# A change to a kernel

A Trainium2 kernel in raw Bass. Each change is traced through the code before it is run; then its result is given, and at the end why.

## The inputs

From the reference program:

~~~python
kernel_name = 'mk_gnn_preln_d1_gnn_r8_870089'
_drawn_inputs = setup_inputs
def setup_inputs(seed: int=0):
    np.random.seed(seed)
    _w = jnp.asarray
    def _rec_inputs():
        import jax
        import jax.numpy as jnp
        _gk = jax.random.key(seed)
        x = -0.000202 + 1 * jax.random.normal(jax.random.fold_in(_gk, 1), (6250, 128), jnp.float32)
        src = jax.random.randint(jax.random.fold_in(_gk, 2), (200000,), 0, 6250, jnp.int32)
        dst = jnp.minimum((6250 * jax.random.uniform(jax.random.fold_in(_gk, 3), (200000,)) ** 2.0).astype(jnp.int32), 49999)
        _o = jnp.argsort(dst, stable=True)
        src = src[_o]
        dst = dst[_o]
        edge_type_30 = jax.random.randint(jax.random.fold_in(_gk, 12), (200000,), 0, 30, jnp.int32)
        return (x, src, dst, edge_type_30)
    x, src, dst, edge_type_30 = _rec_inputs()
    def _L0_gnn_setup():
        import jax, jax.numpy as jnp
        import numpy as np
        N_NODES = 6250
        N_EDGES = 75000
        D_IN = 128
        D_OUT = 128
        NUM_REL = 10
        key = jax.random.key(seed)
        k_x, k_ei, k_et, k_w, k_b = jax.random.split(key, 5)
        x = jax.random.normal(k_x, (N_NODES, D_IN), dtype=jnp.float32)
        edge_index = jax.random.randint(k_ei, (2, N_EDGES), 0, N_NODES, dtype=jnp.int64)
        edge_types = jax.random.randint(k_et, (N_EDGES,), 0, 3 * NUM_REL, dtype=jnp.int64)
        bound = 1.0 / np.sqrt(D_IN)
        W = jax.random.uniform(k_w, (3, D_IN, D_OUT), minval=-bound, maxval=bound, dtype=jnp.float32)
        b = jax.random.uniform(k_b, (3, D_OUT), minval=-bound, maxval=bound, dtype=jnp.float32)
        return {'x': x, 'edge_index': edge_index, 'edge_types': edge_types, 'W': W, 'b': b}
    _L0_gnn_all = _L0_gnn_setup()
    _L0_gnn_in = {k: v for k, v in _L0_gnn_all.items() if k in ('W', 'b')}
    del _L0_gnn_all
    return {'x': x, 'src': src, 'dst': dst, 'edge_type_30': edge_type_30, 'L0_gnn_W': _L0_gnn_in['W'], 'L0_gnn_b': _L0_gnn_in['b']}
def setup_inputs(seed=0):
    import zlib
    import numpy as np
    out = dict(_drawn_inputs(seed))
    spreads = {}
    factors = {'L0_gnn_b': 3.052}
    for name, (base, spread) in spreads.items():
        noise = np.random.default_rng([zlib.crc32(name.encode()), seed]).standard_normal(out[name].shape)
        drawn = base * np.exp(spread * noise) if base else spread * noise
        out[name] = jnp.asarray(drawn.astype(out[name].dtype))
    for name, factor in factors.items():
        out[name] = (out[name] * factor).astype(out[name].dtype)
    return out
~~~

## The kernel

This version passes the check below. Lines that stand in the diff are not repeated here, as marked.

~~~python
from contextlib import ExitStack
import concourse.bass as bass
from concourse import mybir
F32 = mybir.dt.float32
BF16 = mybir.dt.bfloat16
I32 = mybir.dt.int32
ALU = mybir.AluOpType
ACT = mybir.ActivationFunctionType
# ... lines 9 to 15 stand in the diff
def kernel_body(
    nc: bass.Bass,
    x: bass.AP,
    src: bass.AP,
    dst: bass.AP,
    edge_type: bass.AP,
    W: bass.AP,
    b: bass.AP,
    out: bass.AP,
):
    N, D = x.shape
    E = src.shape[0]
    R = W.shape[0]
    RD = R * D
    BLOCKS = -(-N // P)
    NPAD = BLOCKS * P
    LAST_ROWS = N - (BLOCKS - 1) * P
    TILES = -(-E // P)
# ... lines 34 to 54 stand in the diff
            return ctx.enter_context(nc.psum_tensor(name, shape, dt))
# ... lines 56 to 66 stand in the diff
        w_sb = sb("w_sb", [P, R, D], F32)
        b3 = sb("b3", [3, RD], F32)
        b_rest = sb("b_rest", [3, RD], F32)
        b_part = sb("b_part", [3, 3, RD], BF16)
        b_sum = sb("b_sum", [3, RD], F32)
        b_split = sb("b_split", [3, RD], BF16)
        ones3 = sb("ones3", [3, P], BF16)
        ident = sb("ident", [P, P], F32)
        src_rows = sb("src_rows", [P, SLABS, P], I32)
# ... lines 76 to 86 stand in the diff
        edge_ends = sb("edge_ends", [1, 2, NG], F32)
        ends_int = sb("ends_int", [1, 2, NG], I32)
        win_ends = sb("win_ends", [1, 2, NG], I32)
        win_count = sb("win_count", [1, NG], F32)
        extras = sb("extras", [1, NG], F32)
        extras_upto = sb("extras_upto", [1, NG], F32)
# ... lines 93 to 99 stand in the diff
        deg = sb("deg", [P, BLOCKS], F32)
        rdeg = sb("rdeg", [P, BLOCKS], F32)
        ps_t = [ps(f"ps_t{i}", [P, P]) for i in range(2)]
        ps_y = [ps(f"ps_y{i}", [P, RD]) for i in range(2)]
        ps_e = [ps(f"ps_e{i}", [P, TPP * P]) for i in range(2)]
        ps_first = [bank[:, 0:DA] for bank in (ps_y[0], ps_y[1], ps_e[0])]
# ... lines 106 to 111 stand in the diff
        ident_made = sem("ident_made")
        iota_made = sem("iota_made")
        rows_made = sem("rows_made")
        rows_turned = sem("rows_turned")
        rows_copied = sem("rows_copied")
        b_steps = sem("b_steps")
        ends_made = sem("ends_made")
        stats_made = sem("stats_made")
        mv_made = sem("mv_made")
        var_made = sem("var_made")
        std_made = sem("std_made")
        rstd_made = sem("rstd_made")
        centred = sem("centred")
        turned = sem("turned")
        relu_made = sem("relu_made")
        projected = sem("projected")
        y_copied = sem("y_copied")
        y_stored = [sem(f"y_stored{i}") for i in range(YBUF)]
        edges_turned = sem("edges_turned")
        edges_copied = sem("edges_copied")
        ends_turned = sem("ends_turned")
        ends_reduced = sem("ends_reduced")
        plan_steps = sem("plan_steps")
        plan_made = sem("plan_made")
        ones_set = sem("ones_set")
        sums_zeroed = sem("sums_zeroed")
        gathered = [sem(f"gathered{i}") for i in range(RING)]
        tail_gathered = sem("tail_gathered")
        groups_begun = sem("groups_begun")
        idx_copied = sem("idx_copied")
        slots_free = sem("slots_free")
        first_added = sem("first_added")
        extra_added = sem("extra_added")
        onehot_made = sem("onehot_made")
        first_summed = sem("first_summed")
        extra_made = sem("extra_made")
        extra_summed = sem("extra_summed")
        rdeg_made = sem("rdeg_made")
        mean_made = sem("mean_made")
        mean_scaled = sem("mean_scaled")
        result_made = sem("result_made")
        result_stored = sem("result_stored")
        block = ctx.enter_context(nc.Block())
        x_blocks = x[0:(BLOCKS - 1) * P, :].rearrange("(w p) f -> p w f", p=P)
# ... lines 156 to 164 stand in the diff
            last = dram[E - LAST_EDGES:E].rearrange("(a e) -> a e", a=1)
            eng.dma_start(sb_rows[REST_TILES:REST_TILES + 1, FULL_SLABS, 0:LAST_EDGES], last).then_inc(landed, 16)
            if twice:
                eng.dma_start(sb_rows[REST_TILES:REST_TILES + 1, FULL_SLABS, LAST_EDGES:2 * LAST_EDGES],
                              last).then_inc(landed, 16)
# ... lines 170 to 188 stand in the diff
                    y_stored[w % YBUF], 16)
            for c in range(CH):
                sp.wait_ge(result_made, c + 1)
                w0, w1 = c * XCH, (c + 1) * XCH
                if c < CH - 1:
                    sp.dma_start(out_blocks[:, w0:w1, :], x_sb[:, w0:w1, :]).then_inc(result_stored, 16)
                else:
                    sp.dma_start(out_blocks[:, w0:w1 - 1, :], x_sb[:, w0:w1 - 1, :]).then_inc(result_stored, 16)
                    sp.dma_start(out[N - LAST_ROWS:N, :], x_sb[0:LAST_ROWS, w1 - 1, :]).then_inc(result_stored, 16)
# ... lines 198 to 230 stand in the diff
        def _(act):
# ... lines 232 to 261 stand in the diff
                for w in range(c * XCH + DVE_SHARE, (c + 1) * XCH):
                    last = act.activation(sums[:, w, 0:D], sums[:, w, 0:D], ACT.Relu, scale=rdeg[:, w:w + 1])
                last.then_inc(mean_made, 1)
        @block.tensor
        def _(pe):
            pe.wait_ge(ident_made, 2)
            def turn(rows, turned_sem, copied_sem):
                for k in range(SLABS_E):
                    if k >= 2:
                        pe.wait_ge(copied_sem, k - 1)
                    for i in range(min(TPP, SLABS - k * TPP)):
                        last = pe.transpose(ps_e[k % 2][:, i * P:(i + 1) * P], rows[:, k * TPP + i, :], ident[:, :])
                    last.then_inc(turned_sem, 1)
            def turn_ends():
                for m, ends in enumerate((tile_min, tile_max)):
                    for k in range(SLABS_E):
                        n = m * SLABS_E + k
                        if n < 2:
                            pe.wait_ge(edges_copied, SLABS_E)
                        else:
                            pe.wait_ge(ends_reduced, n - 1)
                        for i in range(min(TPP, SLABS - k * TPP)):
# ... lines 284 to 292 stand in the diff
                    pe.transpose(ps_t[w % 2][:, :], normed[:, w % NBUF, :], ident[:, :]).then_inc(turned, 1)
                if w >= 1:
# ... lines 295 to 315 stand in the diff
                    last = pe.matmul(to, onehots[0:rows, j, :], msg[0:rows, slot, j, :],
                                     start=(j == 0), stop=(j == tiles - 1))
                return last
# ... lines 319 to 325 stand in the diff
                    with pe.Fori(1, count) as i:
                        pe.wait_ge(extra_made, before + i)
# ... lines 328 to 378 stand in the diff
                                  ALU.is_ge).then_inc(rows_made, 1)
                dve.wait_ge(rows_made, 1)
                dve.scalar_tensor_tensor(out=rel_rows[:, :, :], in0=type_rows[:, :, :], scalar=float(REL_EDGE),
                                         in1=rel_rows[:, :, :], op0=ALU.is_ge, op1=ALU.add).then_inc(rows_made, 1)
                dve.wait_ge(rows_made, 2)
                dve.scalar_tensor_tensor(out=row_rows[:, :, :], in0=rel_rows[:, :, :], scalar=float(NPAD),
                                         in1=src_rows[:, :, :], op0=ALU.mult, op1=ALU.add).then_inc(rows_made, 1)
            def copy_turned(to, turned_sem, copied_sem):
                for k in range(SLABS_E):
                    k0 = k * TPP * P
                    n = min(TPP * P, SLABS * P - k0)
                    dve.wait_ge(turned_sem, k + 1)
                    dve.tensor_copy(to[:, k0:k0 + n], ps_e[k % 2][:, 0:n]).then_inc(copied_sem, 1)
            def tile_ends():
                dve.wait_ge(dst_landed, 16 * 4)
                dve.tensor_copy(dstf_rows[:, :, :], dst_rows[:, :, :]).then_inc(ends_made, 1)
# ... lines 395 to 404 stand in the diff
                if c == ROWS_AT:
                    copy_turned(row_idx, rows_turned, rows_copied)
                if c == DST_AT - 1:
# ... lines 408 to 425 stand in the diff
                dve.wait_ge(plan_steps, plan_count[0])
            plan_count = [0]
            dve.wait_ge(ends_reduced, 2 * SLABS_E)
            step(dve.tensor_scalar(ends_int[:, :, :], edge_ends[:, :, :], 0.0, float(N - 1), ALU.max, ALU.min))
            step(dve.tensor_scalar(win_ends[:, :, :], ends_int[:, :, :], P.bit_length() - 1, None,
                                   ALU.logical_shift_right))
            step(dve.tensor_tensor(extras[:, :], win_ends[:, 1, :], win_ends[:, 0, :], ALU.subtract))
            step(dve.memset(zeros1[:, :], 0.0))
            step(dve.tensor_tensor_scan(extras_upto[:, :], extras[:, :], zeros1[:, :], 0.0, ALU.add, ALU.add))
            step(dve.tensor_copy(plan[:, :, 0], win_ends[:, 0, :]))
            step(dve.tensor_scalar(plan[:, :, 1], extras[:, :], 1.0, None, ALU.add))
            step(dve.tensor_tensor(plan[:, :, 2], extras_upto[:, :], extras[:, :], ALU.subtract))
            dve.sem_inc(plan_made, 1)
            def load_first(g):
                return dve.value_load(plan[0:1, bass.ds(g, 1), 0:1], min_val=0, max_val=BLOCKS - 1)
            def one_hots(to, g, w, made):
                dve.tensor_tensor(
                    to, dst_col[:, bass.ds(g * GROUP, GROUP)].unsqueeze(2).to_broadcast([P, GROUP, P]),
                    iota[:, bass.ds(w * P, P)].unsqueeze(1).to_broadcast([P, GROUP, P]),
                    ALU.is_equal).then_inc(made, 1)
            def add(bank, w, added):
                where = sums[:, bass.ds(w, 1), :].rearrange("p a f -> p (a f)")
                dve.tensor_tensor(where, where, bank, ALU.add).then_inc(added, 1)
            def add_windows(g, slot):
# ... lines 450 to 456 stand in the diff
                        w = nc.s_assert_within(first + i, 0, BLOCKS - 1, skip_runtime_bounds_check_because=
                                               "the plan's windows end at the last one: the dst behind it are clamped")
                        one_hots(onehot_x[:, :, :], g, w, extra_made)
                        dve.wait_ge(extra_summed, before + i)
# ... lines 461 to 473 stand in the diff
            add_windows(GROUPS, 0)
            dve.wait_ge(first_added, NG)
            dve.tensor_scalar(deg[:, :], sums[:, :, D], 1.0, None, ALU.max).then_inc(rdeg_made, 1)
            dve.wait_ge(rdeg_made, 1)
            dve.reciprocal(rdeg[:, :], deg[:, :]).then_inc(rdeg_made, 1)
            dve.wait_ge(rdeg_made, 2)
            for c in range(CH):
                w0, w1 = c * XCH, (c + 1) * XCH
                for w in range(w0, w0 + DVE_SHARE):
                    dve.tensor_scalar(sums[:, w, 0:D], sums[:, w, 0:D], rdeg[:, w:w + 1], 0.0,
                                      ALU.mult, ALU.max).then_inc(mean_scaled, 1)
                dve.wait_ge(mean_scaled, (c + 1) * DVE_SHARE)
                dve.wait_ge(mean_made, c + 1)
                dve.tensor_tensor(x_sb[:, w0:w1, :], sums[:, w0:w1, 0:D],
                                  x_sb[:, w0:w1, :], ALU.add).then_inc(result_made, 1)
_INS = ['x', 'src', 'dst', 'edge_type_30', 'L0_gnn_W', 'L0_gnn_b']
_OUTS = [((6250, 128), 'float32')]
def kernel(**inputs):
    import numpy as _np
    import concourse.bacc as _bacc
    from concourse import mybir as _mybir
    from concourse.bass_utils import run_bass_kernel_spmd as _run
    nc = _bacc.Bacc("TRN2", target_bir_lowering=False, num_devices=1)
    arrays, args = {}, []
    for name in _INS:
        a = _np.ascontiguousarray(inputs[name])
        arrays[f"in_{name}_dram"] = a
        args.append(nc.dram_tensor(f"in_{name}_dram", a.shape, _mybir.dt.from_np(a.dtype), kind="ExternalInput").ap())
    for i, (shape, dtype) in enumerate(_OUTS):
        dt = _mybir.dt.from_np(_np.dtype(dtype))
        args.append(nc.dram_tensor(f"out_{i}_dram", shape, dt, kind="ExternalOutput").ap())
    kernel_body(nc, *args)
    r = _run(nc, [arrays], core_ids=[0])
    got = tuple(r.results[0][f"out_{i}_dram"] for i in range(len(_OUTS)))
    return got[0]
~~~

## The check

Each version is built for the chip and then run in the instruction-level simulator with its race detector on. The run must end, and the outputs must be finite and agree with the reference within bounds. A version can fail by a data race, a semaphore race, a deadlock, NaN or inf, wrong values, a read of memory that it has not written, or a refusal by the build. The simulator fills memory that was never written with NaN and refuses most reads of bytes that still belong to an earlier tile.

## Change 1, to the kernel above

~~~diff
--- before.py
+++ after.py
@@ -9,7 +9,8 @@
 AX_X = mybir.AxisListType.X
 P = 128
 GROUP = 8
-RING = 3
+RING = 13
+EARLY = 7
 REL_EDGE = 10
 EPS = 1e-5
 YBUF = 4
@@ -34,21 +35,34 @@
     LAST_EDGES = E - (TILES - 1) * P
     GROUPS = TILES // GROUP
     TAIL = TILES - GROUPS * GROUP
-    assert GROUPS % RING == 0 and 0 < TAIL < GROUP and D == P
+    assert GROUPS % RING == 0 and 0 < TAIL < GROUP and D == P and EARLY < RING
+    EARLY_TILES = EARLY * GROUP
+    assert EARLY_TILES <= P
+    ALL = BLOCKS + EARLY_TILES
     SLABS = -(-TILES // P)
     FULL_SLABS = TILES // P
     REST_TILES = TILES - FULL_SLABS * P - 1
     DA = D + 1
     NBUF = 8
-    ROWS_AT, DST_AT = 2, 5
+    ROWS_AT, DST_AT, ENDS_AT = 3, 5, 6
     DVE_SHARE = 2
     TPP = 4
     XCH = 7
     SLABS_E = -(-SLABS // TPP)
     assert BLOCKS % XCH == 0
     CH = BLOCKS // XCH
+    CHUNKS = [(c * XCH, (c + 1) * XCH) for c in range(CH)]
+    CHUNKS += [(BLOCKS + e * GROUP, BLOCKS + (e + 1) * GROUP) for e in range(EARLY)]
+    LAG = 4
     table = nc.dram_tensor("node_table", (R * NPAD, D), F32, kind="Internal").ap()
     with ExitStack() as ctx:
+        SETS = 3
+        def set_of(slot):
+            return SETS - 1 if slot % RING == RING - 1 else slot % RING % 2
+        def rows_of(w):
+            if w < BLOCKS:
+                return x_sb[:, w, :]
+            return msg[:, (w - BLOCKS) // GROUP, (w - BLOCKS) % GROUP, 0:D]
         def sb(name, shape, dt):
             return ctx.enter_context(nc.sbuf_tensor(name, shape, dt))
         def ps(name, shape, dt=F32):
@@ -56,11 +70,11 @@
         def sem(name):
             return ctx.enter_context(nc.semaphore(name))
         x_sb = sb("x_sb", [P, BLOCKS, D], F32)
-        stats = sb("stats", [P, BLOCKS, 6], F32)
-        mv = sb("mv", [P, BLOCKS, 2], F32)
-        var_eps = sb("var_eps", [P, BLOCKS], F32)
-        std = sb("std", [P, BLOCKS], F32)
-        rstd = sb("rstd", [P, BLOCKS], F32)
+        stats = sb("stats", [P, ALL, 6], F32)
+        mv = sb("mv", [P, ALL, 2], F32)
+        var_eps = sb("var_eps", [P, ALL], F32)
+        std = sb("std", [P, ALL], F32)
+        rstd = sb("rstd", [P, ALL], F32)
         normed = sb("normed", [P, NBUF, D], F32)
         hT = sb("hT", [P, 2, P], F32)
         y_sb = sb("y_sb", [P, YBUF, RD], F32)
@@ -76,11 +90,16 @@
         dst_rows = sb("dst_rows", [P, SLABS, P], I32)
         type_rows = sb("type_rows", [P, SLABS, P], I32)
         rel_rows = sb("rel_rows", [P, SLABS, P], F32)
-        row_rows = sb("row_rows", [P, SLABS, P], F32)
-        dstf_rows = sb("dstf_rows", [P, SLABS, P], F32)
-        row_idx = sb("row_idx", [P, SLABS * P], I32)
+        row_rows = rel_rows
+        first_src = sb("first_src", [P, P], F32)
+        first_type = sb("first_type", [P, P], F32)
+        early_idx = sb("early_idx", [P, EARLY_TILES], I32)
+        over = sb("over", [P, 2, EARLY_TILES], F32)
+        of_rel = sb("of_rel", [P, R, EARLY_TILES], F32)
         idx_ring = sb("idx_ring", [P, RING, GROUP], I32)
-        dst_col = sb("dst_col", [P, SLABS * P], F32)
+        dstf_rows = type_rows[:, :, :].bitcast(F32)
+        row_idx = src_rows[:, :, :].rearrange("p s e -> p (s e)")
+        dst_col = dst_rows[:, :, :].rearrange("p s e -> p (s e)").bitcast(F32)
         tile_min = sb("tile_min", [P, SLABS], F32)
         tile_max = sb("tile_max", [P, SLABS], F32)
         NG = GROUPS + 1
@@ -93,7 +112,7 @@
         zeros1 = sb("zeros1", [1, NG], F32)
         plan = sb("plan", [1, NG, 3], I32)
         iota = sb("iota", [P, NPAD], F32)
-        onehot = sb("onehot", [P, RING, GROUP, P], F32)
+        onehot = sb("onehot", [P, SETS, GROUP, P], F32)
         onehot_x = sb("onehot_x", [P, GROUP, P], F32)
         msg = sb("msg", [P, RING, GROUP, DA], F32)
         sums = sb("sums", [P, BLOCKS, DA], F32)
@@ -106,6 +125,17 @@
         ps_x = ps("ps_x", [P, DA])
         x_landed = [sem(f"x_landed{c}") for c in range(CH)]
         pads_set = sem("pads_set")
+        first_landed = sem("first_landed")
+        first_made = sem("first_made")
+        first_turned = sem("first_turned")
+        early_idx_made = sem("early_idx_made")
+        over_made = sem("over_made")
+        of_rel_made = sem("of_rel_made")
+        early_landed = [sem(f"early_landed{e}") for e in range(EARLY)]
+        early_part = sem("early_part")
+        early_added = sem("early_added")
+        early_chosen = sem("early_chosen")
+        iota_seeded = sem("iota_seeded")
         rows_landed = sem("rows_landed")
         dst_landed = sem("dst_landed")
         consts_landed = sem("consts_landed")
@@ -156,9 +186,9 @@
         out_blocks = out[0:(BLOCKS - 1) * P, :].rearrange("(w p) f -> p w f", p=P)
         table_rows = table.rearrange("(g w p) f -> w p g f", g=R, p=P)
         PADS = 4
-        def edge_loads(eng, sb_rows, dram, twice, landed):
-            eng.dma_start(sb_rows[:, 0:FULL_SLABS, :],
-                          dram[0:FULL_SLABS * P * P].rearrange("(s p e) -> p s e", p=P, e=P)).then_inc(landed, 16)
+        def edge_loads(eng, sb_rows, dram, s0, twice, landed):
+            eng.dma_start(sb_rows[:, s0:FULL_SLABS, :],
+                          dram[s0 * P * P:FULL_SLABS * P * P].rearrange("(s p e) -> p s e", p=P, e=P)).then_inc(landed, 16)
             rest = FULL_SLABS * P * P
             eng.dma_start(sb_rows[0:REST_TILES, FULL_SLABS, :],
                           dram[rest:rest + REST_TILES * P].rearrange("(p e) -> p e", e=P)).then_inc(landed, 16)
@@ -170,19 +200,21 @@
         assert 2 * LAST_EDGES == P
         @block.sync
         def _(sp):
-            sp.wait_ge(pads_set, PADS)
+            for rows, dram in ((src_rows, src), (type_rows, edge_type)):
+                sp.dma_start(rows[:, 0, :], dram[0:P * P].rearrange("(p e) -> p e", e=P)).then_inc(first_landed, 16)
             for c in range(CH):
-                w0, w1 = c * XCH, (c + 1) * XCH
+                w0, w1 = CHUNKS[c]
                 if c < CH - 1:
                     sp.dma_start(x_sb[:, w0:w1, :], x_blocks[:, w0:w1, :]).then_inc(x_landed[c], 16)
                 else:
                     sp.dma_start(x_sb[:, w0:w1 - 1, :], x_blocks[:, w0:w1 - 1, :]).then_inc(x_landed[c], 16)
                     sp.dma_start(x_sb[0:LAST_ROWS, w1 - 1, :], x[N - LAST_ROWS:N, :]).then_inc(x_landed[c], 16)
                 if c == 1:
-                    edge_loads(sp, type_rows, edge_type, False, rows_landed)
-                    edge_loads(sp, src_rows, src, False, rows_landed)
+                    sp.wait_ge(pads_set, PADS)
+                    edge_loads(sp, type_rows, edge_type, 1, False, rows_landed)
+                    edge_loads(sp, src_rows, src, 1, False, rows_landed)
                 if c == 3:
-                    edge_loads(sp, dst_rows, dst, True, dst_landed)
+                    edge_loads(sp, dst_rows, dst, 0, True, dst_landed)
             for w in range(BLOCKS):
                 sp.wait_ge(y_copied, w + 1)
                 sp.dma_start(table_rows[w], y_sb[:, w % YBUF, :].rearrange("p (g f) -> p g f", g=R)).then_inc(
@@ -198,33 +230,40 @@
             sp.wait_ge(result_stored, 16 * (CH + 1))
         @block.gpsimd
         def _(pool):
-            pool.memset(x_sb[:, BLOCKS - 1, :], 0.0).then_inc(pads_set, 1)
-            for rows in (src_rows, dst_rows, type_rows):
-                pool.memset(rows[:, FULL_SLABS, :], 0).then_inc(pads_set, 1)
             pool.memset(ident[:, :], 0.0).then_inc(ident_made, 1)
             pool.wait_ge(ident_made, 1)
             pool.affine_select(out=ident[:, :], in_=ident[:, :], compare_op=ALU.not_equal, fill=1.0,
                                base=0, pattern=[[-1, P]], channel_multiplier=1).then_inc(ident_made, 1)
-            pool.iota(iota[:, :], [[1, NPAD]], base=0, channel_multiplier=0,
-                      allow_small_or_imprecise_dtypes=True).then_inc(iota_made, 1)
+            pool.memset(x_sb[:, BLOCKS - 1, :], 0.0).then_inc(pads_set, 1)
+            for rows in (src_rows, dst_rows, type_rows):
+                pool.memset(rows[:, FULL_SLABS, :], 0).then_inc(pads_set, 1)
             pool.memset(msg[:, :, :, D:DA], 1.0).then_inc(ones_set, 1)
-            pool.memset(sums[:, :, :], 0.0).then_inc(sums_zeroed, 1)
+            pool.iota(iota[:, 0:XCH * P], [[1, XCH * P]], base=0, channel_multiplier=0,
+                      allow_small_or_imprecise_dtypes=True).then_inc(iota_seeded, 1)
+            pool.wait_ge(early_idx_made, 1)
+            for t in range(EARLY_TILES):
+                pool.indirect_dma_start(
+                    rows_of(BLOCKS + t), None, x,
+                    bass.IndirectOffsetOnAxis(ap=early_idx[:, t:t + 1], axis=0)).then_inc(early_landed[t // GROUP], 16)
             def gather(slot, j, rows, landed):
                 pool.indirect_dma_start(
                     msg[0:rows, slot, j, 0:D], None, table,
                     bass.IndirectOffsetOnAxis(ap=idx_ring[0:rows, slot, j:j + 1], axis=0)).then_inc(landed, 16)
             for i in range(YBUF):
                 pool.wait_ge(y_stored[i], 16 * len(range(i, BLOCKS, YBUF)))
-            pool.sem_inc(slots_free, RING)
-            with pool.Fori(0, GROUPS // RING) as r:
+            for s in range(EARLY, RING):
+                pool.wait_ge(idx_copied, s - EARLY + 1)
+                for j in range(GROUP):
+                    gather(s, j, P, gathered[s])
+            with pool.Fori(1, GROUPS // RING) as r:
                 for s in range(RING):
-                    pool.wait_ge(idx_copied, r * RING + s + 1)
-                    pool.wait_ge(slots_free, r * RING + s + 1)
+                    pool.wait_ge(idx_copied, r * RING + s + 1 - EARLY)
+                    pool.wait_ge(slots_free, (r - 1) * RING + s + 1)
                     pool.sem_inc(groups_begun, 1)
                     for j in range(GROUP):
                         gather(s, j, P, gathered[s])
-            pool.wait_ge(slots_free, GROUPS + 1)
-            pool.wait_ge(idx_copied, GROUPS + 1)
+            pool.wait_ge(idx_copied, GROUPS + 1 - EARLY)
+            pool.wait_ge(slots_free, GROUPS - RING + 1)
             for j in range(TAIL):
                 gather(0, j, P if j < TAIL - 1 else LAST_EDGES, tail_gathered)
         @block.scalar
@@ -232,30 +271,48 @@
             act.dma_start(w_sb[:, :, :], W.rearrange("g k f -> k g f")).then_inc(consts_landed, 16)
             for i in range(3):
                 act.dma_start(b3[i:i + 1, :], b.rearrange("(a g) f -> a (g f)", a=1)).then_inc(consts_landed, 16)
-            for w in range(BLOCKS + 1):
-                if w < BLOCKS and w % XCH == 0:
-                    for c in ([0, 1] if w == 0 else [w // XCH + 1] if w // XCH + 1 < CH else []):
-                        act.wait_ge(var_made, c + 1)
-                        act.activation(std[:, c * XCH:(c + 1) * XCH], var_eps[:, c * XCH:(c + 1) * XCH],
-                                       ACT.Sqrt).then_inc(std_made, 1)
-                if w < BLOCKS:
+            act.wait_ge(iota_seeded, 1)
+            for c in range(1, CH):
+                act.add(iota[:, c * XCH * P:(c + 1) * XCH * P], iota[:, 0:XCH * P], float(c * XCH * P)).then_inc(
+                    iota_made, 1)
+            def root(c):
+                w0, w1 = CHUNKS[c]
+                act.wait_ge(var_made, c + 1)
+                act.activation(std[:, w0:w1], var_eps[:, w0:w1], ACT.Sqrt).then_inc(std_made, 1)
+            root(0)
+            for w in range(ALL + 1):
+                for c, (w0, _) in enumerate(CHUNKS):
+                    if w == w0 and c < CH:
+                        root(c + 1)
+                    if w == w0 and c > CH:
+                        root(c)
+                if w < ALL:
                     act.wait_ge(turned, w + 1)
                     if w >= 2:
                         act.wait_ge(projected, w - 1)
                     act.activation(hT[:, w % 2, :], ps_t[w % 2][:, :], ACT.Relu).then_inc(relu_made, 1)
-                if w >= 1:
-                    v = w - 1
+                v = w - 1
+                if v >= 0:
                     act.wait_ge(projected, v + 1)
+                if 0 <= v < BLOCKS:
                     if v >= YBUF:
                         act.wait_ge(y_stored[v % YBUF], 16 * (v // YBUF))
                     act.activation(y_sb[:, v % YBUF, :], ps_y[v % 2][:, :], ACT.Copy).then_inc(y_copied, 1)
-            act.wait_ge(rows_copied, SLABS_E)
-            with act.Fori(0, GROUPS // RING) as r:
+                if v >= BLOCKS:
+                    act.wait_ge(of_rel_made, R)
+                    act.activation(rows_of(v), ps_y[v % 2][:, 0:D], ACT.Copy,
+                                   scale=of_rel[:, 0, v - BLOCKS:v - BLOCKS + 1]).then_inc(early_part, 1)
+                if w == BLOCKS - 1:
+                    act.wait_ge(rows_copied, SLABS_E)
+                    for s in range(EARLY, RING):
+                        act.activation(idx_ring[:, s, :], row_idx[:, s * GROUP:(s + 1) * GROUP],
+                                       ACT.Copy).then_inc(idx_copied, 1)
+            with act.Fori(1, GROUPS // RING) as r:
                 for s in range(RING):
-                    act.wait_ge(slots_free, r * RING + s + 1)
+                    act.wait_ge(slots_free, (r - 1) * RING + s + 1)
                     act.activation(idx_ring[:, s, :], row_idx[:, bass.ds((r * RING + s) * GROUP, GROUP)],
                                    ACT.Copy).then_inc(idx_copied, 1)
-            act.wait_ge(slots_free, GROUPS + 1)
+            act.wait_ge(slots_free, GROUPS - RING + 1)
             act.activation(idx_ring[:, 0, 0:TAIL], row_idx[:, GROUPS * GROUP:TILES], ACT.Copy).then_inc(idx_copied, 1)
             act.wait_ge(rdeg_made, 2)
             for c in range(CH):
@@ -284,9 +341,12 @@
                             last = pe.matmul(ps_e[n % 2][0:1, i * P:(i + 1) * P],
                                              ends[:, k * TPP + i:k * TPP + i + 1], ident[:, :], start=True, stop=True)
                         last.then_inc(ends_turned, 1)
+            pe.wait_ge(first_made, 2)
+            for i, rows in enumerate((first_src, first_type)):
+                pe.transpose(ps_e[i][:, 0:P], rows[:, :], ident[:, :]).then_inc(first_turned, 1)
             pe.wait_ge(consts_landed, 64)
-            for w in range(BLOCKS + 1):
-                if w < BLOCKS:
+            for w in range(ALL + 1):
+                if w < ALL:
                     pe.wait_ge(centred, w + 1)
                     if w >= 2:
                         pe.wait_ge(relu_made, w - 1)
@@ -295,21 +355,26 @@
                     v = w - 1
                     if v == 0:
                         pe.wait_ge(b_steps, 9)
-                    if v >= 2:
+                    if 2 <= v < BLOCKS + 2:
                         pe.wait_ge(y_copied, v - 1)
+                    if v >= BLOCKS + 2:
+                        pe.wait_ge(early_chosen, v - 1 - BLOCKS)
                     pe.matmul(ps_y[v % 2][:, :], ones3[:, :], b_split[:, :], start=True, stop=False)
                     pe.wait_ge(relu_made, v + 1)
                     pe.matmul(ps_y[v % 2][:, :], hT[:, v % 2, :], w_sb[:, :, :].rearrange("k g f -> k (g f)"),
                               start=False, stop=True).then_inc(projected, 1)
                 if w == ROWS_AT * XCH:
+                    pe.wait_ge(early_idx_made, 1)
+                    pe.wait_ge(over_made, 2)
                     pe.wait_ge(rows_made, 3)
                     turn(row_rows, rows_turned, rows_copied)
                 if w == DST_AT * XCH:
                     pe.wait_ge(rows_copied, SLABS_E)
                     pe.wait_ge(ends_made, 1)
                     turn(dstf_rows, edges_turned, edges_copied)
-            pe.wait_ge(ends_made, 3)
-            turn_ends()
+                if w == ENDS_AT * XCH:
+                    pe.wait_ge(ends_made, 3)
+                    turn_ends()
             def sum_tiles(to, onehots, slot, tiles, last_rows):
                 for j in range(tiles):
                     rows = P if j < tiles - 1 else last_rows
@@ -319,7 +384,8 @@
             def sum_windows(g, slot, landed, level, tiles, last_rows):
                 pe.wait_ge(onehot_made, g + 1)
                 pe.wait_ge(landed, level)
-                sum_tiles(ps_first[slot], onehot[:, slot, :, :], slot, tiles, last_rows).then_inc(first_summed, 1)
+                sum_tiles(ps_first[set_of(slot)], onehot[:, set_of(slot), :, :], slot, tiles, last_rows).then_inc(
+                    first_summed, 1)
                 count = pe.value_load(plan[0:1, bass.ds(g, 1), 1:2], min_val=1, max_val=BLOCKS)
                 with pe.If(count > 1):
                     before = pe.value_load(plan[0:1, bass.ds(g, 1), 2:3], min_val=0, max_val=NG * BLOCKS)
@@ -328,51 +394,92 @@
                         sum_tiles(ps_x[:, :], onehot_x, slot, tiles, last_rows).then_inc(extra_summed, 1)
             pe.wait_ge(plan_made, 1)
             pe.wait_ge(ones_set, 1)
-            pe.wait_ge(y_copied, BLOCKS)
-            with pe.Fori(0, GROUPS // RING) as r:
+            pe.wait_ge(early_chosen, EARLY_TILES)
+            for s in range(EARLY):
+                sum_windows(s, s, early_chosen, (s + 1) * GROUP, GROUP, P)
+            for s in range(EARLY, RING):
+                sum_windows(s, s, gathered[s], 16 * GROUP, GROUP, P)
+            with pe.Fori(1, GROUPS // RING) as r:
                 for s in range(RING):
-                    sum_windows(r * RING + s, s, gathered[s], (r + 1) * (16 * GROUP), GROUP, P)
+                    sum_windows(r * RING + s, s, gathered[s], (r if s < EARLY else r + 1) * (16 * GROUP), GROUP, P)
             sum_windows(GROUPS, 0, tail_gathered, 16 * TAIL, TAIL, LAST_EDGES)
         @block.vector
         def _(dve):
+            dve.wait_ge(first_landed, 32)
+            dve.tensor_copy(first_src[:, :], src_rows[:, 0, :]).then_inc(first_made, 1)
+            dve.tensor_copy(first_type[:, :], type_rows[:, 0, :]).then_inc(first_made, 1)
+            dve.wait_ge(first_turned, 1)
+            dve.tensor_copy(early_idx[:, :], ps_e[0][:, 0:EARLY_TILES]).then_inc(early_idx_made, 1)
+            dve.wait_ge(first_turned, 2)
+            for i in range(2):
+                dve.tensor_scalar(over[:, i, :], ps_e[1][:, 0:EARLY_TILES], float((i + 1) * REL_EDGE), None,
+                                  ALU.is_ge).then_inc(over_made, 1)
+            dve.wait_ge(over_made, 2)
+            dve.tensor_scalar(of_rel[:, 0, :], over[:, 0, :], -1.0, 1.0, ALU.mult, ALU.add).then_inc(of_rel_made, 1)
+            dve.tensor_tensor(of_rel[:, 1, :], over[:, 0, :], over[:, 1, :], ALU.subtract).then_inc(of_rel_made, 1)
+            dve.tensor_copy(of_rel[:, 2, :], over[:, 1, :]).then_inc(of_rel_made, 1)
+            dve.memset(sums[:, :, :], 0.0).then_inc(sums_zeroed, 1)
             dve.memset(ones3[:, :], 1.0).then_inc(b_steps, 1)
-            dve.wait_ge(consts_landed, 64)
-            dve.wait_ge(ident_made, 2)
-            dve.tensor_copy(b_part[:, 0, :], b3[:, :]).then_inc(b_steps, 1)
-            dve.wait_ge(b_steps, 2)
-            dve.tensor_tensor(b_rest[:, :], b3[:, :], b_part[:, 0, :], ALU.subtract).then_inc(b_steps, 1)
-            dve.wait_ge(b_steps, 3)
-            dve.tensor_copy(b_part[:, 1, :], b_rest[:, :]).then_inc(b_steps, 1)
-            dve.wait_ge(b_steps, 4)
-            dve.tensor_tensor(b_part[:, 2, :], b_rest[:, :], b_part[:, 1, :], ALU.subtract).then_inc(b_steps, 1)
-            dve.wait_ge(b_steps, 5)
-            dve.tensor_scalar(b_sum[:, :], b_part[:, 0, :], ident[0:3, 0:1], None, ALU.mult).then_inc(b_steps, 1)
-            for i in (1, 2):
-                dve.wait_ge(b_steps, 5 + i)
-                dve.scalar_tensor_tensor(out=b_sum[:, :], in0=b_part[:, i, :], scalar=ident[0:3, i:i + 1],
-                                         in1=b_sum[:, :], op0=ALU.mult, op1=ALU.add).then_inc(b_steps, 1)
-            dve.wait_ge(b_steps, 8)
-            dve.tensor_copy(b_split[:, :], b_sum[:, :]).then_inc(b_steps, 1)
-            def norm_stats(c):
-                w0, w1 = c * XCH, (c + 1) * XCH
-                dve.wait_ge(x_landed[c], 16 if c < CH - 1 else 32)
-                for w in range(w0, w1):
-                    dve.bn_stats(stats[:, w, :], x_sb[:, w, :]).then_inc(stats_made, 1)
+            def bias_rows():
+                dve.wait_ge(consts_landed, 64)
+                dve.wait_ge(ident_made, 2)
+                dve.tensor_copy(b_part[:, 0, :], b3[:, :]).then_inc(b_steps, 1)
+                dve.wait_ge(b_steps, 2)
+                dve.tensor_tensor(b_rest[:, :], b3[:, :], b_part[:, 0, :], ALU.subtract).then_inc(b_steps, 1)
+                dve.wait_ge(b_steps, 3)
+                dve.tensor_copy(b_part[:, 1, :], b_rest[:, :]).then_inc(b_steps, 1)
+                dve.wait_ge(b_steps, 4)
+                dve.tensor_tensor(b_part[:, 2, :], b_rest[:, :], b_part[:, 1, :], ALU.subtract).then_inc(b_steps, 1)
+                dve.wait_ge(b_steps, 5)
+                dve.tensor_scalar(b_sum[:, :], b_part[:, 0, :], ident[0:3, 0:1], None, ALU.mult).then_inc(b_steps, 1)
+                for i in (1, 2):
+                    dve.wait_ge(b_steps, 5 + i)
+                    dve.scalar_tensor_tensor(out=b_sum[:, :], in0=b_part[:, i, :], scalar=ident[0:3, i:i + 1],
+                                             in1=b_sum[:, :], op0=ALU.mult, op1=ALU.add).then_inc(b_steps, 1)
+                dve.wait_ge(b_steps, 8)
+                dve.tensor_copy(b_split[:, :], b_sum[:, :]).then_inc(b_steps, 1)
+            def row_stats(w):
+                dve.bn_stats(stats[:, w, :], rows_of(w)).then_inc(stats_made, 1)
+            def variances(c):
+                w0, w1 = CHUNKS[c]
                 dve.wait_ge(stats_made, w1)
                 for w in range(w0, w1):
                     dve.bn_aggr(mv[:, w, :], stats[:, w, :]).then_inc(mv_made, 1)
                 dve.wait_ge(mv_made, w1)
                 dve.tensor_scalar(var_eps[:, w0:w1], mv[:, w0:w1, 1], EPS, None, ALU.add).then_inc(var_made, 1)
-            def norm(c):
-                w0, w1 = c * XCH, (c + 1) * XCH
+            def rows_arrived(c):
+                if c < CH:
+                    dve.wait_ge(x_landed[c], 16 if c < CH - 1 else 32)
+                else:
+                    dve.wait_ge(early_landed[c - CH], 16 * GROUP)
+            def norm_stats(c):
+                rows_arrived(c)
+                for w in range(*CHUNKS[c]):
+                    row_stats(w)
+                variances(c)
+            def roots(c):
+                w0, w1 = CHUNKS[c]
                 dve.wait_ge(std_made, c + 1)
                 dve.reciprocal(rstd[:, w0:w1], std[:, w0:w1]).then_inc(rstd_made, 1)
                 dve.wait_ge(rstd_made, c + 1)
-                for w in range(w0, w1):
-                    if w >= NBUF:
-                        dve.wait_ge(turned, w - NBUF + 1)
-                    dve.tensor_scalar(normed[:, w % NBUF, :], x_sb[:, w, :], mv[:, w, 0:1], rstd[:, w:w + 1],
-                                      ALU.subtract, ALU.mult).then_inc(centred, 1)
+            def norm_rows(w):
+                if w >= NBUF:
+                    dve.wait_ge(turned, w - NBUF + 1)
+                dve.tensor_scalar(normed[:, w % NBUF, :], rows_of(w), mv[:, w, 0:1], rstd[:, w:w + 1],
+                                  ALU.subtract, ALU.mult).then_inc(centred, 1)
+            def norm(c):
+                roots(c)
+                for w in range(*CHUNKS[c]):
+                    norm_rows(w)
+            def choose(t):
+                v = BLOCKS + t
+                dve.wait_ge(early_part, t + 1)
+                for g in range(1, R):
+                    dve.scalar_tensor_tensor(
+                        out=rows_of(v), in0=ps_y[v % 2][:, g * D:(g + 1) * D], scalar=of_rel[:, g, t:t + 1],
+                        in1=rows_of(v), op0=ALU.mult, op1=ALU.add).then_inc(early_added if g < R - 1 else early_chosen, 1)
+                    if g < R - 1:
+                        dve.wait_ge(early_added, (R - 2) * t + g)
             def edge_rows():
                 dve.wait_ge(rows_landed, 16 * 6)
                 dve.tensor_scalar(rel_rows[:, :, :], type_rows[:, :, :], float(2 * REL_EDGE), None,
@@ -395,10 +502,23 @@
                 dve.wait_ge(ends_made, 1)
                 dve.tensor_reduce(tile_min[:, :], dstf_rows[:, :, :], AX_X, ALU.min).then_inc(ends_made, 1)
                 dve.tensor_reduce(tile_max[:, :], dstf_rows[:, :, :], AX_X, ALU.max).then_inc(ends_made, 1)
+            def group_ends():
+                for m, op in enumerate((ALU.min, ALU.max)):
+                    for k in range(SLABS_E):
+                        n = m * SLABS_E + k
+                        t0 = k * TPP * P
+                        tiles = min(TPP * P, GROUPS * GROUP - t0)
+                        dve.wait_ge(ends_turned, n + 1)
+                        last = dve.tensor_reduce(edge_ends[:, m, t0 // GROUP:(t0 + tiles) // GROUP],
+                                                 ps_e[n % 2][0:1, 0:tiles].rearrange("a (g j) -> a g j", j=GROUP), AX_X, op)
+                        if k == SLABS_E - 1:
+                            last = dve.tensor_reduce(edge_ends[:, m, GROUPS:NG],
+                                                     ps_e[n % 2][0:1, tiles:tiles + TAIL], AX_X, op)
+                        last.then_inc(ends_reduced, 1)
             norm_stats(0)
+            bias_rows()
             for c in range(CH):
-                if c + 1 < CH:
-                    norm_stats(c + 1)
+                norm_stats(c + 1)
                 norm(c)
                 if c == ROWS_AT - 1:
                     edge_rows()
@@ -408,18 +528,22 @@
                     tile_ends()
                 if c == DST_AT:
                     copy_turned(dst_col, edges_turned, edges_copied)
-            for m, op in enumerate((ALU.min, ALU.max)):
-                for k in range(SLABS_E):
-                    n = m * SLABS_E + k
-                    t0 = k * TPP * P
-                    tiles = min(TPP * P, GROUPS * GROUP - t0)
-                    dve.wait_ge(ends_turned, n + 1)
-                    last = dve.tensor_reduce(edge_ends[:, m, t0 // GROUP:(t0 + tiles) // GROUP],
-                                             ps_e[n % 2][0:1, 0:tiles].rearrange("a (g j) -> a g j", j=GROUP), AX_X, op)
-                    if k == SLABS_E - 1:
-                        last = dve.tensor_reduce(edge_ends[:, m, GROUPS:NG],
-                                                 ps_e[n % 2][0:1, tiles:tiles + TAIL], AX_X, op)
-                    last.then_inc(ends_reduced, 1)
+                if c == ENDS_AT:
+                    group_ends()
+            for c in range(CH, CH + EARLY):
+                roots(c)
+                if c + 1 < CH + EARLY:
+                    rows_arrived(c + 1)
+                for w in range(*CHUNKS[c]):
+                    norm_rows(w)
+                    if c + 1 < CH + EARLY:
+                        row_stats(w + GROUP)
+                    if w - BLOCKS >= LAG:
+                        choose(w - BLOCKS - LAG)
+                if c + 1 < CH + EARLY:
+                    variances(c + 1)
+            for t in range(EARLY_TILES - LAG, EARLY_TILES):
+                choose(t)
             def step(ins):
                 plan_count[0] += 1
                 ins.then_inc(plan_steps, 1)
@@ -450,7 +574,7 @@
                 first = load_first(g)
                 count = dve.value_load(plan[0:1, bass.ds(g, 1), 1:2], min_val=1, max_val=BLOCKS)
                 dve.wait_ge(first_summed, g + 1)
-                add(ps_first[slot], first, first_added)
+                add(ps_first[set_of(slot)], first, first_added)
                 with dve.If(count > 1):
                     before = dve.value_load(plan[0:1, bass.ds(g, 1), 2:3], min_val=0, max_val=NG * BLOCKS)
                     with dve.Fori(1, count) as i:
@@ -461,13 +585,12 @@
                         dve.wait_ge(first_added, g + 1)
                         add(ps_x[:, :], w, extra_added)
                         dve.wait_ge(extra_added, before + i)
-            dve.wait_ge(iota_made, 1)
+            dve.wait_ge(iota_made, CH - 1)
             dve.wait_ge(sums_zeroed, 1)
-            one_hots(onehot[:, 0, :, :], 0, load_first(0), onehot_made)
+            one_hots(onehot[:, set_of(0), :, :], 0, load_first(0), onehot_made)
             with dve.Fori(0, GROUPS // RING) as r:
                 for s in range(RING):
-                    nxt = (s + 1) % RING
-                    one_hots(onehot[:, nxt, :, :], r * RING + s + 1, load_first(r * RING + s + 1), onehot_made)
+                    one_hots(onehot[:, set_of(s + 1), :, :], r * RING + s + 1, load_first(r * RING + s + 1), onehot_made)
                     add_windows(r * RING + s, s)
                     dve.wait_ge(first_added, r * RING + s + 1)
                     dve.sem_inc(slots_free, 1)
~~~

### Trace

Step 1. Hunks in order.
- Constants: RING 3→13, EARLY=7, EARLY_TILES=56, ALL=49+56=105. CHUNKS gets seven 8-row chunks, 7..13, starting at 49, 57, and so on. LAG=4.
- Helpers: `set_of` (three one-hot sets) and `rows_of` (x_sb or msg).
- SBUF: stats to rstd sized by ALL; row_rows, dstf_rows, row_idx and dst_col become aliases; first_src, first_type, early_idx, over and of_rel are new; msg and idx_ring are resized.
- New semaphores: first_*, early_*, over_made, of_rel_made, iota_seeded.
- SP: slab 0 of src and type loads first; the pads wait moves to c==1.
- Pool: short iota, 56 early gathers of x, gathers of slots 7..12, ring loop from 1.
- ACT: iota extension, `root`, early parts, idx copies moved.
- PE: first transposes, loop to ALL, turn_ends at w=42, peeled groups.
- DVE: first-tile preparation, sums memset, `choose`, group_ends at c=6, early chunks, `set_of`.

Step 2. Sizes. TILES=1563, LAST_EDGES=64, GROUPS=195=15*13, TAIL=3, SLABS=13. Bytes per partition:
- x_sb 25088, stats 2520, mv 840, three row statistics 1260, normed 4096, hT 1024, y_sb 6144: 40972.
- w_sb 1536, bias buffers 7680, ones3 256, ident 512: 50956.
- Four edge-row buffers 26624: 77580.
- First-tile buffers 2368, idx_ring 416, tile ends 104: 80468.
- Three end buffers 4704, four NG rows 3136, plan 2352: 90660.
- iota 25088, onehot 12288, onehot_x 4096, msg 53664, sums 25284, deg and rdeg 392: 211472.
The Trainium skill puts usable space at about 208 KiB, 212992 bytes. Rounding each tensor up to 32 bytes adds 304, giving 211776. It fits narrowly. PSUM tensors are unchanged.

Step 3. Are the aliases overwritten while live? edge_rows writes rel_rows, then row_rows in place, with waits at rows_made 1 and 2. PE turns it after `pe.wait_ge(rows_made, 3)`, and DVE writes row_idx over src_rows only after rows_turned, so the src read is finished. dstf_rows overwrites type_rows at c=4, after edge_rows at c=2 has waited on its type reads. dst_col overwrites dst_rows after edges_turned, which follows ends_made 1. All three are ordered.

Step 4. First tiles. SP loads slab 0 of both; DVE waits first_landed 32. Pool memsets touch slab 12 only. PE waits first_made 2 and writes ps_e[0] and ps_e[1]; DVE reads each after first_turned 1 and 2. The turn at w=21 waits early_idx_made 1 and over_made 2, covering both reads. of_rel is 1-over0, over0-over1, over1, three increments, matching `act.wait_ge(of_rel_made, R)`. Does the last x block land under its memset? `sp.wait_ge(pads_set, PADS)` stands at c==1, before the c=6 load.

Step 5. iota. Pool writes 0..895 and ACT adds 896*c for c=1..6. DVE waits iota_made 6, and ACT itself waited for iota_seeded, so the seed is covered too. How the builder lowers the float constant of `act.add` is not shown; the operation itself is a ScalarE one.

Step 6. Main loop with 49 blocks. PE at w=21 needs centred 22, from norm(3); its last row 27 needs turned 20, already met. The turn at w=35 and turn_ends at w=42 follow the same shape: norm(6)'s row 48 needs turned 41, and group_ends comes after it. ACT's root(7) at w=42 needs var_made 8; DVE's `norm_stats(c + 1)` at c=6 makes it before norm(6). It waits early_landed[0] 128, eight gathers of 16, issued once early_idx_made is 1. This part advances.

Step 7. Early chunk 7, rows 49..56. DVE `roots(7)` needs std_made 8, given at w=42. DVE then runs norm_rows(49..56). `if w - BLOCKS >= LAG: choose(w - BLOCKS - LAG)` gives w=53→0, 54→1, 55→2, 56→3. choose(3) waits early_part 4, from ACT's v=52. PE's projection of v=52 waits early_chosen 52-50=2, already given. So early_chosen reaches 4. `variances(8)` follows and raises var_made to 9.

Step 8. Chunk 8 on DVE opens with `roots(8)`: `dve.wait_ge(std_made, c + 1)`, that is 9. Who gives the ninth? ACT calls `root(c)` under `w == w0 and c > CH`, with w0=57, so at the top of iteration w=57. The other branch, c < CH, stops at root(7), so std_made is 8 until then.

Step 9. Can ACT reach w=57? In iteration w=56 it waits turned 57; PE transposes row 56 after centred 57, which is met. It waits projected 55, met once v=54 is projected, whose guard is early_chosen 4. It issues relu for row 56. Then v=55: `act.wait_ge(projected, v + 1)`, that is projected 56.

Step 10. PE projects v=55 in iteration w=56. Its guard is `pe.wait_ge(early_chosen, v - 1 - BLOCKS)` = 55-1-49 = 5. Could that count be off by one in the harmless direction? v=55 uses ps_y[1], last filled by v=53, tile t=4; `choose` increments early_chosen once per t (g=2), so 5 means choose(4) has run. The number is what the bank reuse needs, and early_chosen has no other source.

Step 11. choose(4) is issued on DVE at w=57, after `roots(8)` and norm_rows(57). The ring closes: DVE waits std_made 9; ACT must finish w=56, which needs projected 56; PE needs early_chosen 5; that needs DVE past roots(8). Each engine's waits sit in its own program order, so no schedule avoids this.

Step 12. Does an earlier fault come first? The early parts write rows_of(v) in msg only after projected v+1, which follows centred, turned and relu, so DVE's read of that row is done. row_stats(w+8) reads a chunk already awaited by rows_arrived. PE's v=49 and v=50 wait y_copied 48 and 49, covering banks 1 and 0. ACT's idx copies at w=48 wait rows_copied 4; Pool's gathers go to slots 7..12, apart from the early slots 0..6, after all y_stored waits. In choose, the early_added wait is t+1, met by its own g=1 increment. No race appears before the stall.

Step 13. The later ring code (`set_of`, gathered levels, slots_free) is never reached. The forecast is a deadlock at the boundary between early chunks 7 and 8: PE before projecting v=55, ACT at projected 56, DVE at std_made 9. It is certain on every schedule. The remaining doubt is a build refusal over `act.add` or over the narrow SBUF margin.

Verdict before the run: it deadlocks (chance of passing: 3 in 100).

### Result

The version deadlocked.

~~~text
DeadlockException: Deadlock detected!
simulate(): machine quiescent with 12 timeline(s) still parked — deadlock:
  Core 0: PE waits for DVE, DVE waits for ACT, ACT waits for PE.
  The program has branches, so an instruction said to be still to come may never run.
  Core 0: PE is stuck at I-2291 (Matmult, kernel.py:362): early_chosen (Sem123) is 4 and must be >= 5. DVE I-4599 (TensorScalarPtr, kernel.py:478) would add 1, but comes 5 instructions after I-4590, where DVE is stuck; 51 more instructions would add to it.
  Core 0: DVE is stuck at I-4590 (Reciprocal, kernel.py:463): std_made (Sem138) is 8 and must be >= 9. ACT I-1318 (Activation, kernel.py:281) would add 1, but comes 2 instructions after I-1315, where ACT is stuck; 5 more instructions would add to it.
  Core 0: ACT is stuck at I-1315 (EventSemaphore, just before kernel.py:303): projected (Sem143) is 55 and must be >= 56. PE I-2293 (Matmult, kernel.py:364) would add 1, but comes 1 instruction after I-2291, where PE is stuck; 49 more instructions would add to it.
  Core 0: PL is stuck at I-6636 (FusedRegOps, just before kernel.py:249): idx_copied (Sem172) is 6 and must be >= 7. ACT I-1640 (Activation, kernel.py:313) would add 1, but comes 206 instructions after I-1315, where ACT is stuck; 13 more instructions would add to it.
  Core 0: SP is stuck at I-172 (DMACopy, kerne
~~~

## Trying a fix

Steps 8 to 11 found this: DVE's `roots(8)` holds at std_made 8 of 9, ACT at projected 55 of 56 and PE at early_chosen 4 of 5. A repair must put ACT's `root(8)` ahead of that projected wait; moving it one row earlier does.

~~~diff
--- before.py
+++ after.py
@@ -285,5 +285,5 @@
                     if w == w0 and c < CH:
                         root(c + 1)
-                    if w == w0 and c > CH:
+                    if w == w0 - 1 and c > CH:
                         root(c)
                 if w < ALL:
~~~

ACT now waits for var_made 9 at the top of w=56. DVE's `variances(8)` needs `choose(3)`, hence early_part 4, which ACT gave at w=53, so the new wait closes no ring. `roots(8)` then frees `choose(4)`. Chunks 9 to 13 keep the same distances. The ring counts end at idx_copied 189 and slots_free 183, as the waits ask, and neighbouring one-hot sets differ. The code behind the stall has not run, so a hidden race remains the main risk. Chance of passing: 88 in 100.

The patched version passed the check.

The run confirms that moving `root(c)` to `w0 - 1` lets every chunk boundary pass; the patched version was not run on a chip. It cures the fault. ACT gives up starting row `w0 - 1`'s Relu ahead of the next `var_made`. By hand `w0 - 2` also opens the ring, and so does `LAG = 3` alone; both are untested. The second leaves `root(8)` behind the projected wait, so "must put" is too strong. "slots_free 183" is only the last wait's level; DVE ends at 195.

## Why change 1 failed

The deciding rule is in the code: each engine meets its waits in program order, so an increment placed behind a wait that depends on it never comes.

Before the change, ACT took each later root one chunk ahead, and `y_copied`, which guards PE's reuse of a bank, was given by ACT, not by DVE. A chip would hang too; the Trainium skill's page on debugging hangs lists unsatisfiable semaphore waits as a cause.

The trace in hindsight. The forecast of a deadlock was right, and steps 8 to 11 decided it. Step 13 is too wide in saying that the later ring code is never reached: the message shows Pool parked at idx_copied 6 against 7, which is the first wait of its ring loop (r=1, s=0: 13 + 1 - 7).

The result settles the two build doubts: the narrow SBUF margin and the float constant of `act.add` did not stop the build. Beyond that first wait of Pool, the ring code that step 13 left untraced was not reached in the failing run. The patched version ran it and passed the check.

To carry over. When a software pipeline across engines is given a lag, take the first chunk boundary by hand: list what each engine must finish before the next chunk's first wait, and check that the lagged consumer has released enough buffers (here PSUM banks) for the producer of that wait to be reached.
